# Moving window keys and reciprocal deviations into a PSUM bank as Vector-engine operands, and regrouping the path-choice matmul around that bank

A Trainium2 kernel in raw Bass, reviewed for correctness before it was run.

## The reference

~~~python
import numpy as np
import jax
import jax.numpy as jnp
def _softmax(x, axis=-1):
    return jax.nn.softmax(x, axis=axis)
def _gelu(x):
    return jax.nn.gelu(x, approximate=True)
def _silu(x):
    return jax.nn.silu(x)
def _sigmoid(x):
    return jax.nn.sigmoid(x)
def _layernorm(x, axis=-1, eps=1e-05):
    m = jnp.mean(x, axis=axis, keepdims=True)
    v = jnp.var(x, axis=axis, keepdims=True)
    return (x - m) / jnp.sqrt(v + eps)
def _scatter_add(tgt, idx, src, axis=0):
    return tgt.at[idx].add(src)
def _segment_sum(src, seg, n):
    return jax.ops.segment_sum(src, seg, n)
kernel_name = 'mk_gnn_preln_d2_gnn_r64_59b6d0'
def setup_inputs(seed: int=0):
    np.random.seed(seed)
    _w = jnp.asarray
    def _rec_inputs():
        import jax
        import jax.numpy as jnp
        _gk = jax.random.key(seed)
        x = -0.000202 + 1 * jax.random.normal(jax.random.fold_in(_gk, 1), (100000, 64), jnp.float32)
        src = jax.random.randint(jax.random.fold_in(_gk, 2), (50000,), 0, 100000, jnp.int32)
        dst = jax.random.randint(jax.random.fold_in(_gk, 3), (50000,), 0, 100000, jnp.int32)
        _o = jnp.argsort(dst, stable=True)
        src = src[_o]
        dst = dst[_o]
        edge_attr_32 = -5.16925e-05 + 1.00005 * jax.random.normal(jax.random.fold_in(_gk, 13), (50000, 32), jnp.float32)
        return (x, src, dst, edge_attr_32)
    x, src, dst, edge_attr_32 = _rec_inputs()
    def _L0_gnn_setup():
        import jax, jax.numpy as jnp
        import numpy as np
        N_NODES = 100000
        N_EDGES = 50000
        EDGE_OUT = 32
        HID = 128
        NODE_OUT = 64
        N_GRAPHS = 16
        key = jax.random.key(seed)
        ks = jax.random.split(key, 9)
        x = jax.random.normal(ks[0], (N_NODES, 64), dtype=jnp.float32)
        edge_index = jax.random.randint(ks[1], (2, N_EDGES), 0, N_NODES, dtype=jnp.int64)
        edge_attr = jax.random.normal(ks[2], (N_EDGES, EDGE_OUT), dtype=jnp.float32)
        u = jax.random.normal(ks[3], (N_GRAPHS, 1), dtype=jnp.float32)
        batch = jnp.sort(jax.random.randint(ks[4], (N_NODES,), 0, N_GRAPHS, dtype=jnp.int64))
        d_in = 3 * EDGE_OUT + 1
        W1 = jax.random.normal(ks[5], (d_in, HID), dtype=jnp.float32) / np.sqrt(d_in)
        b1 = jnp.zeros((HID,), dtype=jnp.float32)
        W2 = jax.random.normal(ks[6], (HID, NODE_OUT), dtype=jnp.float32) / np.sqrt(HID)
        b2 = jnp.zeros((NODE_OUT,), dtype=jnp.float32)
        return {'x': x, 'edge_index': edge_index, 'edge_attr': edge_attr, 'u': u, 'batch': batch, 'W1': W1, 'b1': b1, 'W2': W2, 'b2': b2}
    _L0_gnn_all = _L0_gnn_setup()
    _L0_gnn_in = {k: v for k, v in _L0_gnn_all.items() if k in ('u', 'W1', 'b1', 'W2', 'b2')}
    del _L0_gnn_all
    def _L1_gnn_setup():
        import jax, jax.numpy as jnp
        import numpy as np
        N_NODES = 100000
        key = jax.random.key(seed)
        k1, k2, k3, k4, k5 = jax.random.split(key, 5)
        feat = jax.random.normal(k1, (N_NODES, 64), dtype=jnp.float32)
        W = jax.random.normal(k2, (64, 64), dtype=jnp.float32) * 0.125
        b = jax.random.normal(k3, (64,), dtype=jnp.float32) * 0.01
        E = 25000
        src = jax.random.randint(k4, (E,), 0, N_NODES, dtype=jnp.int32)
        dst = jax.random.randint(k5, (E,), 0, N_NODES, dtype=jnp.int32)
        return {'feat': feat, 'W': W, 'b': b, 'src': src, 'dst': dst}
    _L1_gnn_all = _L1_gnn_setup()
    _L1_gnn_in = {k: v for k, v in _L1_gnn_all.items() if k in ('W', 'b')}
    del _L1_gnn_all
    return {'x': x, 'src': src, 'dst': dst, 'edge_attr_32': edge_attr_32, 'L0_gnn_u': _L0_gnn_in['u'], 'L0_gnn_W1': _L0_gnn_in['W1'], 'L0_gnn_b1': _L0_gnn_in['b1'], 'L0_gnn_W2': _L0_gnn_in['W2'], 'L0_gnn_b2': _L0_gnn_in['b2'], 'L1_gnn_W': _L1_gnn_in['W'], 'L1_gnn_b': _L1_gnn_in['b']}
def reference(x, src, dst, edge_attr_32, L0_gnn_u, L0_gnn_W1, L0_gnn_b1, L0_gnn_W2, L0_gnn_b2, L1_gnn_W, L1_gnn_b):
    import jax
    import jax.numpy as jnp
    def _L0_gnn_ref(x, edge_index, edge_attr, u, batch, W1, b1, W2, b2):
        import jax, jax.numpy as jnp
        import numpy as np
        N_NODES = 100000
        N_EDGES = 50000
        EDGE_OUT = 32
        HID = 128
        NODE_OUT = 64
        N_GRAPHS = 16
        N = x.shape[0]
        row = edge_index[0]
        seg_sum = jax.ops.segment_sum(edge_attr, row, num_segments=N)
        seg_max = jax.ops.segment_max(edge_attr, row, num_segments=N)
        cnt = jax.ops.segment_sum(jnp.ones((edge_attr.shape[0], 1), edge_attr.dtype), row, num_segments=N)
        seg_mean = seg_sum / jnp.maximum(cnt, 1.0)
        seg_max = jnp.where(cnt > 0, seg_max, 0.0)
        h = jnp.concatenate([seg_sum, seg_max, seg_mean, u[batch]], axis=1)
        h = jax.nn.relu(h @ W1 + b1)
        return h @ W2 + b2
    def _L1_gnn_ref(feat, W, b, src, dst):
        import jax, jax.numpy as jnp
        import numpy as np
        N_NODES = 100000
        agg = jax.ops.segment_sum(feat[src], dst, num_segments=feat.shape[0])
        h = agg @ W.T + b
        return jax.nn.relu(h)
    edge_index = jnp.stack([src, dst])
    batch0 = jnp.zeros((100000,), jnp.int32)
    h = jnp.maximum(_layernorm(x, axis=-1), 0.0)
    x = x + _L0_gnn_ref(h, edge_index, edge_attr_32, L0_gnn_u, batch0, L0_gnn_W1, L0_gnn_b1, L0_gnn_W2, L0_gnn_b2)
    h = jnp.maximum(_layernorm(x, axis=-1), 0.0)
    x = x + _L1_gnn_ref(h, L1_gnn_W, L1_gnn_b, src, dst)
    return x
_drawn_inputs = setup_inputs
def setup_inputs(seed=0):
    import zlib
    import numpy as np
    out = dict(_drawn_inputs(seed))
    spreads = {'L0_gnn_b1': (0.0, 0.1), 'L0_gnn_b2': (0.0, 0.1)}
    factors = {'L1_gnn_b': 8.0}
    for name, (base, spread) in spreads.items():
        noise = np.random.default_rng([zlib.crc32(name.encode()), seed]).standard_normal(out[name].shape)
        drawn = base * np.exp(spread * noise) if base else spread * noise
        out[name] = jnp.asarray(drawn.astype(out[name].dtype))
    for name, factor in factors.items():
        out[name] = (out[name] * factor).astype(out[name].dtype)
    return out
~~~

## The kernel before

This version passed the check below.

Parts that the change does not touch are left out, as marked.

~~~python
from contextlib import ExitStack
import concourse.bass as bass
from concourse import mybir
F32 = mybir.dt.float32
I32 = mybir.dt.int32
U32 = mybir.dt.uint32
U8 = mybir.dt.uint8
BF16 = mybir.dt.bfloat16
F16 = mybir.dt.float16
ALU = mybir.AluOpType
ACT = mybir.ActivationFunctionType
AX = mybir.AxisListType
P = 128
N = 100000
E = 50000
FE = 32
D = 64
HID = 128
EPS = 1e-5
COLS = 512
POS = P * COLS
BT = 4
BLK = BT * P
BLOCKS = -(-E // BLK)
PAIRS = BLOCKS // 2
STEP = 1024
UNIT = 128
PER = 8
WP = 112
CONST = (126, 127)
AHEAD = 1
REC = 66
KEY = 64
ROW = 4 * REC
GROUPS = 800
SPAN = 12
LAST = BLOCKS * PER
PAD = GROUPS * UNIT
DUMMY = STEP
ROWS = BLOCKS * STEP + DUMMY
HALF_E = E // 2
LOW = 15
SPLIT = 507 * P
LOW_TOP = SPLIT + 255
HIGH_ADD = 2 ** 16 + 256 - SPLIT
BIG = 3.4028e38
XRING = 8
HRING = 2
LEAD = 4
SP_LOADS = (6, 4)
RRING = 4
WRING = 4
ORING = 3
TAIL = 12
SRC_REC, SRC_WIN, SRC_HOT, SRC_EXP, SRC_ADD, SRC_PUT = 1, 3, 5, 6, 7, 9
DST_TAKE, DST_CONV, DST_REC, DST_WIN, DST_HOT, DST_EXP, DST_ADD, DST_PUT = 1, 2, 3, 6, 8, 9, 10, 12
assert BLOCKS % 2 == 0 and N <= BLOCKS * STEP and PAD % STEP == 0
assert HALF_E < 2 ** LOW and LOW_TOP < 255 * 256 and PAD + HIGH_ADD < 2 ** 17
assert BT * REC <= DUMMY // P * D
assert HRING * STEP <= SPAN * GROUPS // 2
def valid(n):
    return 0 <= n < BLOCKS
def build(nc, x, src, dst, edge_attr, u, W1, b1, W2, b2, W, b, src_keys, dst_keys, src_cols, dst_cols, dst_lines, out):
    T = nc.dram_tensor("node_table", [ROWS, D], F32).ap()
    rows_src = nc.dram_tensor("rows_src", [3, POS], F32).ap()
    rows_dst = nc.dram_tensor("rows_dst", [1, POS], F32).ap()
    recs = [nc.dram_tensor(f"records{s}", [(BLOCKS + 1) * BLK, REC], F32).ap() for s in range(2)]
    with ExitStack() as ctx:
        def sb(name, shape, dt=F32):
            return ctx.enter_context(nc.sbuf_tensor(name, shape, dt))
        def ps(name, shape):
            return ctx.enter_context(nc.psum_tensor(name, shape, F32))
        def sem(name):
            return ctx.enter_context(nc.semaphore(name))
        def several(name, k):
            return [sem(f"{name}_{b_}") for b_ in range(k)]
        def two(name):
            return several(name, 2)
        ident = sb("ident", [P, P])
        one = sb("one", [P, P])
        pos_i = sb("pos_i", [P, COLS], I32)
        pos_f = sb("pos_f", [P, COLS])
        next_pos = sb("next_pos", [P, COLS])
        low_i = sb("low_i", [P, COLS], I32)
# ... lines 85 to 90 left out
        shifted = sb("shifted", [P, P + 2])
        node_of_i = sb("node_of_i", [P, STEP], I32)
        node_of = sb("node_of", [P, STEP])
        base_i = sb("base_i", [P, GROUPS], I32)
        group_of = sb("group_of", [P, GROUPS], F16)
# ... lines 96 to 192 left out
        p_e = [[p_t, p_u], [p_t, p_u, p_z[1]]]
        p_d = [[p_m[0]], [p_m[0], p_z[0]]]
        p_s = [(p_t, p_u), p_m]
        s_w = sem("weights_loaded")
        s_const = sem("constants_made")
# ... lines 198 to 213 left out
        s_base = sem("starts_summed")
        s_wrong = sem("wrong_counted")
        s_wsum = sem("wrong_summed")
        s_fast = sem("choice_made")
        table_ok = sem("table_ok")
        s_tail = sem("tail_filled")
        s_tt = two("to_turn")
        s_pt = two("pe_turned")
        s_pw = sem("pe_weights")
        s_flip = sem("flips_counted")
        s_keys = sem("keys_made")
        s_gi = sem("gather_indices_ready")
        s_col = sem("sorted_columns_copied")
        s_row = sem("rows_ready")
        s_rw = sem("rows_written")
        s_wts = sem("weights_ready")
        pool_blocks = sem("pool_blocks")
        pe_blocks = sem("pe_blocks")
        sp_steps = sem("sp_steps")
        s_r0 = sem("r0_ready")
        s_preset = sem("windows_preset")
        s_preset1 = sem("dst_onehots_preset")
        s_start = sem("src_starts_ready")
        gathered = several("gathered", XRING)
        rows_in = two("rows_in")
        scaled, turned, scanned, feats_ok = sem("scaled"), sem("turned"), sem("scanned"), sem("feats_ok")
        z_ok, hid_ok, m_ok = sem("z_ok"), sem("hid_ok"), sem("m_ok")
        copied, keyed = sem("records_copied"), sem("keys_copied")
        rec_out = several("rec_out", RRING)
        win_in = several("win_in", WRING)
        hot_ok, expanded, added = sem("hot_ok"), sem("expanded"), sem("added")
        d_in = [two(f"dense_in{s}") for s in range(2)]
        d_out = [several(f"dense_out{s}", ORING) for s in range(2)]
        tail_in, tail_out = sem("tail_rows_in"), sem("tail_rows_out")
        stat_ok, var_ok, sd_ok, rstd_ok = sem("stat_ok"), sem("var_ok"), sem("sd_ok"), sem("rstd_ok")
        h_ok, ht_ok, hts_ok = sem("h_ok"), sem("ht_ok"), sem("hts_ok")
        g_dense_in, g_dense_ok, g_dense_out = two("g_dense_in"), two("g_dense_ok"), two("g_dense_out")
        g_row_in, g_row_ok, g_sent = two("g_row_in"), two("g_row_ok"), two("g_sent")
        g_pad, g_dst_in, g_rows_stored = sem("g_pad"), sem("g_dst_in"), sem("g_rows_stored")
        g_edge, g_source, g_x = sem("g_edge"), sem("g_source"), sem("g_x")
        g_bits, g_high, g_row = sem("g_bits"), sem("g_high"), sem("g_row")
        g_stat, g_var, g_sd, g_rstd = sem("g_stat"), sem("g_var"), sem("g_sd"), sem("g_rstd")
        g_norm, g_h, g_ht, g_c = sem("g_norm"), sem("g_h"), sem("g_ht"), sem("g_c")
        g_agg, g_carry, g_y, g_rec, g_stored = sem("g_agg"), sem("g_carry"), sem("g_y"), sem("g_rec"), sem("g_stored")
        turn_from, moves = [], 9 * 10 // 2
        for k in range(10, 17):
            turn_from.append(moves % 2)
            moves += 1 + (k - 9)
            turn_from.append(moves % 2)
            moves += 9
        key_tiles = [kb, ka]
        sorted_in, spare = key_tiles[moves % 2], key_tiles[1 - moves % 2]
        block = ctx.enter_context(nc.Block())
        def as_row(c):
            return c.rearrange("(a n) -> a n", a=1)
        def as_rows(c):
            return c.rearrange("(p j) -> p j", j=COLS)
        def win_count(k):
            return sum(16 * PER for j in range(k % WRING, k + 1, WRING))
        def delta(k):
            side, n = divmod(k, BLOCKS)
            return p_d[side][n % len(p_d[side])][:, 0:BT * D].rearrange("p (t d) -> p t d", d=D)
        tail_rows = [ka, kb, ha, hb, tm, td, nodef, gidx_f, dn_f, ds_f, ends, sign_out]
        assert len(tail_rows) == TAIL and TAIL % 2 == 0
        ringed = (PAIRS, PAIRS - TAIL // 2)
        def tail_of(m):
            return tail_rows[m - (BLOCKS - TAIL)][:, :]
        def tail_block(table, m):
            return table[STEP * m:STEP * (m + 1), :].rearrange("(p s) d -> p (s d)", p=P)
        def rows_of(table, k):
            return table[STEP * 2 * k:STEP * (2 * k + 2), :].rearrange("(b p t) d -> p b (t d)", b=2, p=P)
        def looped_rows(table, m):
            return table[bass.ds(STEP * m, STEP), :].rearrange("(q p t) d -> p q (t d)", p=P, t=2)
        def buf_rows(tile, b_=0):
            return tile[:, b_, :].rearrange("p (q r) -> p q r", q=4)
        rec_bytes = [recs[s].rearrange("e r -> (e r)").bitcast(U8) for s in range(2)]
        def window_rows(side, at):
            return rec_bytes[side][bass.ds(at, WP * ROW)].rearrange("(p b) -> p b", b=ROW)
        def rec_rows(side, n):
            return recs[side][BLK * n:BLK * (n + 1), :].rearrange("(p t) r -> p (t r)", t=BT)
        @block.sync
        def _(sp):
# ... lines 296 to 316 left out
            for t in (T, out):
                sp.dma_start(t[BLOCKS * STEP:ROWS, :].rearrange("(p c) d -> p (c d)", p=P), pad_rec[:, :]).then_inc(s_tail, 16)
            def store_row(r, tile, nth):
                sp.wait_ge(s_row, nth)
# ... lines 321 to 325 left out
            def windows(side, m):
# ... lines 327 to 333 left out
                if side == 1 or m == BLOCKS - 1:
                    sp.wait_ge(expanded, g - WRING + 1)
                for q in range(SP_LOADS[side]):
                    sp.dma_start(win[g % WRING][0:WP, q, :].bitcast(U8), window_rows(side, at[q])).then_inc(win_in[g % WRING], 16)
            def load_dense(side, k, table):
                if k >= 2 or side == 1:
# ... lines 340 to 347 left out
            for n in range(BLOCKS + SRC_PUT + 2):
                if n == SRC_WIN:
                    sp.wait_ge(s_preset, WRING)
                    sp.wait_ge(s_tail, 64)
                    sp.wait_ge(s_start, 1)
# ... lines 353 to 414 left out
        def _(pool):
# ... lines 416 to 428 left out
            pool.wait_ge(s_numbers, 1)
            g.iota(limit_i[:, :], [[BLK, GROUPS // PER], [0, PER]], base=(AHEAD + 1) * BLK - 2 * WP, channel_multiplier=0).then_inc(s_numbers, 1)
            pool.wait_ge(s_numbers, 2)
            g.iota(node_of_i[:, :], [[1, STEP]], base=0, channel_multiplier=0).then_inc(s_numbers, 1)
            pool.wait_ge(s_numbers, 3)
            pool.wait_ge(s_keys, 1)
# ... lines 435 to 457 left out
            def gather_attr(n):
                behind = n - LEAD
                for t in range(BT):
                    if t == 0 and n >= XRING:
                        pool.wait_ge(turned, n - XRING + 1)
                    if t == 1 and valid(behind):
                        pool.wait_ge(feats_ok, behind + 1)
                    elif t == 2 and valid(behind - SRC_ADD):
                        pool.wait_ge(added, behind - SRC_ADD + 1)
                    elif t == 3 and valid(behind - SRC_HOT):
                        pool.wait_ge(hot_ok, behind - SRC_HOT + 1)
                    g.indirect_dma_start(
                        out=xa[n % XRING][:, t, 0:FE], out_offset=None, in_=edge_attr,
                        in_offset=bass.IndirectOffsetOnAxis(ap=gi[0][:, BT * n + t:BT * n + t + 1], axis=0)).then_inc(gathered[n % XRING], 16)
            def gather_x(n):
                k = BLOCKS + n
                behind = n - LEAD
                if n < XRING:
                    pool.wait_ge(turned, k - XRING + 1)
                for t in range(BT):
                    if t == 0 and valid(behind):
                        pool.wait_ge(var_ok, behind + 1)
                    elif t == 1 and valid(behind - DST_HOT):
                        pool.wait_ge(hot_ok, BLOCKS + behind - DST_HOT + 1)
                    elif t == 2 and valid(behind):
                        pool.wait_ge(h_ok, behind + 1)
                    elif t == 3 and valid(behind - DST_ADD):
                        pool.wait_ge(added, BLOCKS + behind - DST_ADD + 1)
                    g.indirect_dma_start(
                        out=xa[k % XRING][:, t, :], out_offset=None, in_=T,
                        in_offset=bass.IndirectOffsetOnAxis(ap=gi[1][:, BT * n + t:BT * n + t + 1], axis=0)).then_inc(gathered[k % XRING], 16)
            pool.wait_ge(s_gi, 1)
            for n in range(BLOCKS):
                gather_attr(n)
            for b_ in range(XRING):
                pool.wait_ge(gathered[b_], 16 * BT * len(range(b_, BLOCKS, XRING)))
            pool.wait_ge(s_base, 2)
            for r, t in enumerate(hot1):
                g.tensor_copy(t[96:P, :, :], ident[96:P, CONST[1]:CONST[1] + 1].unsqueeze(2).to_broadcast([P - 96, PER, UNIT])).then_inc(s_preset1, 1)
                pool.wait_ge(s_preset1, r + 1)
            pool.wait_ge(s_fast, 1)
# ... lines 499 to 529 left out
        def _(act):
# ... lines 531 to 566 left out
            for r, t in enumerate(win):
                s.copy(t[96:P, :, 0:D], added_rows[96:P, :].unsqueeze(1).to_broadcast([P - 96, PER, D])).then_inc(s_preset, 1)
                act.wait_ge(s_preset, r + 1)
            def upper_windows(side, m):
# ... lines 571 to 577 left out
                if side == 1 and m < WRING or m >= BLOCKS - DST_WIN:
                    act.wait_ge(expanded, g - WRING + 1)
                for q in range(PER - SP_LOADS[side]):
                    s.dma_start(win[g % WRING][0:WP, SP_LOADS[side] + q, :].bitcast(U8), window_rows(side, at[q])).then_inc(win_in[g % WRING], 16)
            def load_rows(k):
                act.wait_ge(feats_ok, 2 * k - 2)
# ... lines 584 to 633 left out
            def deviation(n):
                act.wait_ge(var_ok, n + 1)
                s.activation(sd[n % 2][:, :], mv[n % 2][:, :, 1], ACT.Sqrt, bias=eps_t[:, :]).then_inc(sd_ok, 1)
            def take_turned(n):
                act.wait_ge(ht_ok, n + 1)
# ... lines 639 to 651 left out
            with act.Else():
                with s.Fori(0, BLOCKS) as n:
                    act.wait_ge(g_var, n + 1)
                    s.activation(sd[0][:, :], mv[0][:, :, 1], ACT.Sqrt, bias=eps_t[:, :]).then_inc(g_sd, 1)
                    act.wait_ge(g_norm, n + 1)
                    for t in range(BT):
# ... lines 658 to 661 left out
        def _(dve):
# ... lines 663 to 678 left out
            def row_of_empty():
                dve.wait_ge(s_w, 192)
                link(v.scalar_tensor_tensor(bias_z[:, :], w1u[:, :], u_s[:, 0:1], b1_s[:, :], ALU.mult, ALU.add))
                v.tensor_scalar(r0[:, :], bias_z[:, :].to_broadcast([P, P]), 0.0, None, ALU.max).then_inc(s_r0, 1)
                v.tensor_scalar(relub[:, :], b_bc[:, :], 0.0, None, ALU.max)
            def weights_turned():
# ... lines 685 to 699 left out
            def bounds(first_node_i):
                link(v.tensor_scalar(low_node_i[:, 0:1], first_node_i, 7, None, ALU.logical_shift_right))
                link(v.tensor_copy(low_node[:, :], low_node_i[:, 0:1]))
                link(v.tensor_scalar(bound_u[:, :], span_f[:, :], low_node[:, 0:1], None, ALU.add))
                v.tensor_scalar(bound[:, :], bound_u[:, :], float(UNIT), UNIT / 2 - 0.5, ALU.mult, ALU.add).then_inc(s_bound, 1)
            def rows_above():
                for k in range(SPAN):
                    v.tensor_scalar(above[:, k, :], group_of[:, :], bound_u[:, k:k + 1], None, ALU.is_gt)
                dve.wait_ge(s_signs, SPAN * 2)
                link(v.tensor_scalar(less[:, 1:SPAN + 1], signs[:, :], 0.5, COLS / 2, ALU.mult, ALU.add))
                v.tensor_tensor(in_group[:, :], less[:, 1:SPAN + 1], less[:, 0:SPAN], ALU.subtract).then_inc(s_above, 1)
            def dst_group_starts():
                dve.wait_ge(s_near, 1)
# ... lines 713 to 719 left out
            def group_starts():
                dve.wait_ge(s_near, 2)
                v.scalar_tensor_tensor(start_row[0][:, :], start_f[:, :], float(ROW), limit[:, :], ALU.mult, ALU.min).then_inc(s_start, 1)
            def group_checks():
                last = LAST
# ... lines 725 to 729 left out
            def beside_turn(t):
# ... lines 731 to 750 left out
                elif t == 11:
                    positions()
            def permute(tile, up, down):
                v.tensor_scalar(tm[:, :].bitcast(I32), tile[:, :], 2 ** down - 1, up, ALU.bitwise_and, ALU.logical_shift_left)
                link(v.tensor_scalar(td[:, :].bitcast(I32), tile[:, :], down, 2 ** up - 1, ALU.logical_shift_right, ALU.bitwise_and))
# ... lines 756 to 770 left out
            def sort(to_turn, turned_by, beside=lambda t: None):
# ... lines 772 to 789 left out
                def exchange_halves(d, of=None, half_of=None, last=False, turned_next=False):
# ... lines 791 to 801 left out
                    step[0] += 1
                    v.tensor_tensor(apart, hlo, hhi, ALU.subtract).then_inc(s_v, 1)
                    v.tensor_tensor(to_lo, lo, hi, ALU.max)
                    v.tensor_tensor(to_hi, lo, hi, ALU.min)
# ... lines 806 to 843 left out
            def decode(side):
                link(v.tensor_scalar(srcs_i[:, :], sorted_in[:, :].bitcast(I32), 2 ** LOW - 1, None, ALU.bitwise_and))
                link(v.scalar_tensor_tensor(gidx_f[:, :], half_a[:, :], float(HALF_E), srcs_i[:, :], ALU.mult, ALU.add))
                v.tensor_scalar(gidx_f[:, :], gidx_f[:, :], float(E - 1), None, ALU.min).then_inc(s_tt[side], 1)
                link(v.tensor_scalar(node_i[:, :].bitcast(U32), sorted_in[:, :].bitcast(U32), LOW, None, ALU.logical_shift_right))
                v.tensor_scalar(nodef[:, :], node_i[:, :], -1.0, float(LOW_TOP), ALU.mult, ALU.add)
# ... lines 850 to 857 left out
            def prepare(side, ka, kb):
# ... lines 859 to 875 left out
                if side == 0:
# ... lines 877 to 879 left out
                    link(v.scalar_tensor_tensor(kb[:, :], ka[:, :], -1.0, next_pos[:, :], ALU.mult, ALU.add))
                    v.reciprocal(ha[:, :], kb[:, :]).then_inc(s_tt[side], 1)
                    dve.wait_ge(s_tt[side], 19)
                    v.tensor_scalar(hb[:, :], ha[:, :], -1.0, 1.0, ALU.mult, ALU.add).then_inc(s_row, 1)
                link(v.tensor_tensor(ka[:, :], nodef[:, :], dummy_f[:, :], ALU.subtract))
                v.tensor_tensor(ka[:, :], ka[:, :], ends[:, :], ALU.mult)
                link(v.scalar_tensor_tensor(kb[:, :], nodef[:, :], 1.0, ends[:, :], ALU.add, ALU.mult))
# ... lines 887 to 890 left out
                    to_columns(sx, p_t)
                    link(to_columns(rn[side], p_u))
            dve.wait_ge(s_src, 16)
            encode()
            v.tensor_copy(rowmax[:, :], psign[:, :]).then_inc(s_keys, 1)
            sort(s_tt[0], s_pt[0], beside_turn)
            decode(0)
            link(v.tensor_copy(low_node_i[:, 1:2], nodef[:, 0:1]))
            bounds(low_node_i[:, 1:2])
            prepare(0, sorted_in, spare)
            link(v.memset(carry[:, :], 0.0))
            def scale_attr(n):
                dve.wait_ge(gathered[n % XRING], 16 * BT * (n // XRING + 1))
                v.tensor_tensor(xa[n % XRING][:, :, FE:2 * FE], xa[n % XRING][:, :, 0:FE],
                                share[:, BT * n:BT * (n + 1)].unsqueeze(2).to_broadcast([P, BT, FE]), ALU.mult).then_inc(scaled, 1)
            def scans(n):
                dve.wait_ge(turned, n + 1)
                if n % 2 == 0:
                    dve.wait_ge(rows_in[n // 2 % 2], 48 * (n // 4 + 1))
                if n >= 1:
                    dve.wait_ge(feats_ok, n)
                f, c, at = feats[n % 2], c_rows[n // 2 % 2], BLK * (n % 2)
                first = carry[:, 0:1] if n == 0 else feats[(n - 1) % 2][:, BLK - 1:BLK]
                v.tensor_tensor_scan(f[0:64, :], c[0:64, at:at + BLK], p_g[n % 2][0:64, :], first[0:64],
                                     ALU.mult, ALU.add)
                v.tensor_tensor_scan(f[64:96, :], c[64:96, at:at + BLK], p_g[n % 2][0:32, :], first[64:96],
                                     ALU.min, ALU.max).then_inc(feats_ok, 1)
            def onehots(side, m):
                k = BLOCKS * side + m
                if side == 1 and m < HRING:
                    dve.wait_ge(s_preset1, HRING)
                elif side == 1:
                    dve.wait_ge(expanded, k - HRING + 1)
                dve.wait_ge(win_in[k % WRING], win_count(k))
                v.scalar_tensor_tensor(hots[side][m % HRING][0:WP, :, :],
                                       win[k % WRING][0:WP, :, KEY:KEY + 1].to_broadcast([WP, PER, UNIT]), -float(STEP * m),
                                       node_of[0:WP, :].rearrange("p (s n) -> p s n", n=UNIT), ALU.add, ALU.is_equal).then_inc(hot_ok, 1)
            def add_dense(side, m):
                k, pair_, b_ = BLOCKS * side + m, m // 2, m % 2
                dve.wait_ge(expanded, k + 1)
                if pair_ >= ringed[side]:
                    if m == 2 * ringed[side]:
                        dve.wait_ge(tail_in, 16 * TAIL)
                    v.scalar_tensor_tensor(tail_of(m), p_e[side][m % len(p_e[side])][:, :], 0.0, tail_of(m),
                                           ALU.max, ALU.add).then_inc(added, 1)
                    return
                if b_ == 0:
                    dve.wait_ge(d_in[side][pair_ % 2], 16 * (pair_ // 2 + 1))
                    if pair_ >= ORING:
                        dve.wait_ge(d_out[side][pair_ % ORING], 16 * (pair_ // ORING))
                to = p_e[side][m % len(p_e[side])]
                if side == 0:
                    ins = v.tensor_tensor(dout[pair_ % ORING][:, b_, :], to[:, :], din[pair_ % 2][:, b_, :], ALU.add)
                else:
                    ins = v.scalar_tensor_tensor(dout[pair_ % ORING][:, b_, :], to[:, :], 0.0, din[pair_ % 2][:, b_, :], ALU.max, ALU.add)
                ins.then_inc(added, 1)
            def less_constant(n):
                dve.wait_ge(m_ok, n + 1)
                v.tensor_tensor(rec[n % RRING][:, :, 0:D], delta(n), c_neg[:, :].unsqueeze(1).to_broadcast([P, BT, D]), ALU.add).then_inc(copied, 1)
            dve.wait_ge(s_cast, 2)
            dve.wait_ge(s_near, 1)
            dve.wait_ge(s_col, 1)
            scale_attr(0)
            scale_attr(1)
            for n in range(BLOCKS + SRC_ADD):
                if valid(n):
                    scans(n)
                if valid(n - SRC_ADD):
                    add_dense(0, n - SRC_ADD)
                if valid(n + 2):
                    scale_attr(n + 2)
                if valid(n - SRC_HOT):
                    onehots(0, n - SRC_HOT)
                if valid(n - SRC_REC):
                    less_constant(n - SRC_REC)
                if n == 1:
                    rows_above()
                if n == 9:
                    dve.wait_ge(s_dcols, 16)
                    permute(gi[1], 3, 7)
                    v.tensor_copy(rowmax[:, :], eps_t[:, :]).then_inc(s_drows, 1)
                if n == 3:
                    group_starts()
                if n == 10:
                    dst_group_starts()
                if n == 13:
                    group_checks()
                if n == 15:
                    v.reduce_sum(wrong1[:, :], wrong[:, :], AX.X).then_inc(s_wrong, 1)
                if n == 17:
                    dve.wait_ge(s_wsum, 1)
                    v.tensor_scalar(fast[:, :], p_m[1][0:1, 0:1], 0.0, None, ALU.is_equal).then_inc(s_fast, 1)
            dve.wait_ge(table_ok, 1)
            dve.wait_ge(s_fast, 1)
            links = step[0]
            with dve.If(dve.value_load(fast[0:1, 0:1], min_val=0, max_val=1)):
                def moments(n):
                    k = BLOCKS + n
                    dve.wait_ge(gathered[k % XRING], 16 * BT * (k // XRING + 1))
                    for t in range(BT):
                        last = v.bn_stats(stat[n % 2][:, t, :], xa[k % XRING][:, t, :])
                    last.then_inc(stat_ok, 1)
                    dve.wait_ge(stat_ok, n + 1)
                    for t in range(BT):
                        last = v.bn_aggr(mv[n % 2][:, t, :], stat[n % 2][:, t, :])
                    last.then_inc(var_ok, 1)
                def normalize(n):
                    dve.wait_ge(sd_ok, n + 1)
                    v.reciprocal(rstd[n % 2][:, :], sd[n % 2][:, :]).then_inc(rstd_ok, 1)
                    dve.wait_ge(rstd_ok, n + 1)
                    for t in range(BT):
                        last = v.tensor_scalar(hn[n % 2][:, t, :], xa[(BLOCKS + n) % XRING][:, t, :], mv[n % 2][:, t, 0:1], rstd[n % 2][:, t:t + 1],
                                               ALU.subtract, ALU.mult)
                    last.then_inc(h_ok, 1)
                for n in range(BLOCKS + DST_ADD):
                    if valid(n):
                        moments(n)
                    if valid(n - DST_HOT):
                        onehots(1, n - DST_HOT)
                    if valid(n):
                        normalize(n)
                    if valid(n - DST_ADD):
                        add_dense(1, n - DST_ADD)
            with dve.Else():
                step[0] = links
                dve.wait_ge(s_col, 2)
                def dense(side, row):
                    def step(n):
                        dve.wait_ge(g_dense_in[side], 16 * (n + 1))
                        v.tensor_tensor(dout[0][:, 0, :].rearrange("p (q d) -> p q d", d=D),
                                        din[0][:, 0, :].rearrange("p (q d) -> p q d", d=D),
                                        row[:, :].unsqueeze(1).to_broadcast([P, 2 * BT, D]), ALU.add).then_inc(g_dense_ok[side], 1)
                        dve.wait_ge(g_dense_out[side], 16 * (n + 1))
                        v.tensor_copy(rowmax[:, :], eps_t[:, :])
                    with v.Fori(0, BLOCKS - 1) as n:
                        step(n)
                    step(BLOCKS - 1)
                def stage_rows(side):
                    with v.Fori(0, BLOCKS) as n:
                        dve.wait_ge(g_row_in[side], 16 * (n + 1))
                        v.tensor_copy(whole[:, :, :], rec[0][:, :, 0:D])
                        v.tensor_copy(stage_i[:, :], sx[:, bass.ds(BT * n, BT)]).then_inc(g_row_ok[side], 1)
                        dve.wait_ge(g_sent[side], 16 * BT * (n + 1))
# ... lines 1034 to 1048 left out
                with v.Fori(0, BLOCKS) as n:
# ... lines 1050 to 1053 left out
                    dve.wait_ge(g_bits, n + 1)
                    v.scalar_tensor_tensor(srow_a[:, :], source_i[:, :], -STEP, srow_a[:, :], ALU.bitwise_and, ALU.bitwise_or).then_inc(g_high, 1)
                    dve.wait_ge(g_high, n + 1)
                    v.tensor_tensor(source_i[:, :], srow_a[:, :], srow_b[:, :], ALU.bitwise_or).then_inc(g_row, 1)
# ... lines 1058 to 1066 left out
                    dve.wait_ge(g_sd, n + 1)
                    v.reciprocal(rstd[0][:, :], sd[0][:, :]).then_inc(g_rstd, 1)
                    dve.wait_ge(g_rstd, n + 1)
                    v.scalar_tensor_tensor(nmr[0][:, :], mv[0][:, :, 0], -1.0, rstd[0][:, :], ALU.mult, ALU.mult).then_inc(g_norm, 1)
                    dve.wait_ge(g_ht, n + 1)
                    v.tensor_copy(rowmax[:, :], eps_t[:, :])
# ... lines 1073 to 1078 left out
                    v.scalar_tensor_tensor(whole[:, :, :], p_m[0][:, 0:BT * D].rearrange("p (t d) -> p t d", d=D), 0.0,
                                           relub[:, :].unsqueeze(1).to_broadcast([P, BT, D]),
                                           ALU.max, ALU.subtract).then_inc(g_rec, 1)
                    dve.wait_ge(g_stored, 16 * (n + 1))
                    v.tensor_copy(rowmax[:, :], eps_t[:, :])
# ... lines 1084 to 1087 left out
        def _(pe):
# ... lines 1089 to 1121 left out
            def index_turns(side):
                pe.wait_ge(s_tt[side], 15)
                turn_columns(p_t, gidx_f).then_inc(s_pt[side], 1)
                pe.wait_ge(s_tt[side], 16)
                mm(p_u[:, 258:259], shifted[:, 0:P], side_out[:, 0:1], start=True, stop=True)
                mm(p_u[:, 259:260], shifted[:, 2:P + 2], side_out[:, 1:2], start=True, stop=True).then_inc(s_pt[side], 1)
            sort_turns(s_tt[0], s_pt[0], between_turns)
            index_turns(0)
            pe.wait_ge(s_tt[0], 17)
            tr(p_u[0:1, 0:P], rowmax[:, :], ident[:, :]).then_inc(s_pt[0], 1)
            pe.wait_ge(s_tt[0], 18)
            mm(p_u[:, 256:257], pmax[0:1, 0:P], one[0:1, 0:1], start=True, stop=True).then_inc(s_pt[0], 1)
            pe.wait_ge(s_tt[0], 19)
            turn_columns(p_u, ha).then_inc(s_pt[0], 1)
# ... lines 1136 to 1140 left out
            def turn_attr(n):
# ... lines 1142 to 1144 left out
                for t in range(BT):
                    last = tr(p_g[n % 2][0:2 * FE, t::BT], xa[n % XRING][:, t, :], ident[:, :])
                last.then_inc(turned, 1)
            def layer1(n):
                pe.wait_ge(feats_ok, n + 1)
                mm(p_z[n % 2][:, :], w1_s[:, :], feats[n % 2][:, :], start=True, stop=True).then_inc(z_ok, 1)
            def layer2(n):
                pe.wait_ge(hid_ok, n + 1)
                if n >= 1:
                    pe.wait_ge(copied, n)
                for t in range(BT):
                    last = mm(p_m[0][:, D * t:D * (t + 1)], hid[n % 2][:, P * t:P * (t + 1)], w2_s[:, :], start=True, stop=True)
                last.then_inc(m_ok, 1)
            def expand(side, m):
                k = BLOCKS * side + m
                ring = p_e[side]
                to = ring[m % len(ring)]
                if side == 1 or m >= 2:
                    pe.wait_ge(added, max(k - len(ring) + 1, BLOCKS * side))
                stream(to, BLK)
                pe.wait_ge(hot_ok, k + 1)
                for s in range(PER):
                    last = mm(to[:, D * s:D * (s + 1)], hots[side][m % HRING][:, s, :], win[k % WRING][:, s, 0:D], start=True, stop=True)
                last.then_inc(expanded, 1)
            def stream(bank, width):
                mm(bank[:, 0:width], one[:, :], one[:, :].unsqueeze(1).to_broadcast([P, width // P, P]), start=True, stop=True)
            turn_attr(0)
            for n in range(BLOCKS + SRC_EXP):
                if valid(n + 1):
                    turn_attr(n + 1)
                if n == 2:
                    sum_starts(0, 2)
                if n == 17:
                    pe.wait_ge(s_wrong, 1)
                    mm(p_m[1][0:1, 0:1], wrong1[:, 0:1], one[:, 0:1], start=True, stop=True).then_inc(s_wsum, 1)
                if valid(n - SRC_EXP):
                    expand(0, n - SRC_EXP)
                if valid(n - 1):
                    layer2(n - 1)
                if valid(n):
                    layer1(n)
            pe.wait_ge(s_fast, 1)
            with pe.If(pe.value_load(fast[0:1, 0:1], min_val=0, max_val=1)):
                def turn_h(n):
                    pe.wait_ge(h_ok, n + 1)
                    for h in range(2):
                        last = tr(p_g[n % 2][:, P * h:P * (h + 1)], hn[n % 2][:, 2 * h:2 * h + 2, :].rearrange("p t d -> p (t d)"), ident[:, :])
                    last.then_inc(ht_ok, 1)
                def conv(n):
                    k = BLOCKS + n
                    pe.wait_ge(hts_ok, n + 1)
                    pe.wait_ge(copied, max(k - 1, BLOCKS))
                    for h in range(2):
                        last = mm(p_d[1][n % 2][:, P * h:P * (h + 1)], agg[n % 2][:, P * h:P * (h + 1)], wd[:, :, :].rearrange("p t d -> p (t d)"),
                                  start=True, stop=True)
                    last.then_inc(m_ok, 1)
                for n in range(BLOCKS + DST_EXP):
                    if valid(n - DST_EXP):
                        expand(1, n - DST_EXP)
                    if valid(n - DST_EXP) and valid(n - DST_EXP + 1):
                        pe.wait_ge(added, max(BLOCKS + n - DST_EXP + 1 - len(p_e[1]) + 1, BLOCKS))
                        stream(p_e[1][(n - DST_EXP + 1) % len(p_e[1])], BLK // 2)
                    if valid(n - DST_CONV):
                        conv(n - DST_CONV)
                    if valid(n):
                        turn_h(n)
            with pe.Else():
# ... lines 1212 to 1216 left out
                with nc.tensor.Fori(0, BLOCKS) as n:
                    pe.wait_ge(g_h, n + 1)
                    pe.sem_inc(pe_blocks, 1)
                    for t in range(BT):
                        last = tr(p_g[0][0:D, t::BT], hn[0][:, t, :], ident[:, :])
                    last.then_inc(g_ht, 1)
                    pe.wait_ge(g_agg, n + 1)
                    for t in range(BT):
                        last = mm(p_m[0][:, D * t:D * (t + 1)], gagg[0:D + 1, t::BT], wb_s[:, :], start=True, stop=True)
                    last.then_inc(g_y, 1)
_INS = ['x', 'src', 'dst', 'edge_attr_32', 'L0_gnn_u', 'L0_gnn_W1', 'L0_gnn_b1', 'L0_gnn_W2', 'L0_gnn_b2',
        'L1_gnn_W', 'L1_gnn_b']
def kernel(**inputs):
# ... lines 1230 to 1233 left out
    laid = {name: _np.ascontiguousarray(inputs[name]) for name in _INS}
    padded = _np.zeros((BLOCKS * STEP, D), _np.float32)
    padded[:N] = laid['x']
    laid['x'] = _np.ascontiguousarray(padded.reshape(BLOCKS, PER, P, D).transpose(0, 2, 1, 3)).reshape(BLOCKS * STEP, D)
# ... lines 1238 to 1252 left out
    for name, a in laid.items():
        arrays[f"in_{name}_dram"] = a
        args.append(nc.dram_tensor(f"in_{name}_dram", a.shape, _mybir.dt.from_np(a.dtype), kind="ExternalInput").ap())
    args.append(nc.dram_tensor("out_dram", (ROWS, D), _mybir.dt.float32, kind="ExternalOutput").ap())
# ... lines 1257 to 1261 left out
~~~

## The change

The Vector engine's one-hot compare and its layer-norm scaling should each read only one stream from SBUF, so that they stop competing with GpSimd's gather descriptor generation for the shared port. The eight window keys of a block are therefore copied first into a two-slot strip of `p_m[1]`. `1/sd` is likewise written into a second strip of that bank, and both are read back as broadcast operands of `scalar_tensor_tensor`. The matmul that sums `wrong1` uses the same bank, so its request, its result and its read are drawn together at `n == 15`, with the Vector engine waiting in between.

~~~diff
--- before.py
+++ after.py
@@ -53,8 +53,9 @@
 ORING = 3
 TAIL = 12
 SRC_REC, SRC_WIN, SRC_HOT, SRC_EXP, SRC_ADD, SRC_PUT = 1, 3, 5, 6, 7, 9
 DST_TAKE, DST_CONV, DST_REC, DST_WIN, DST_HOT, DST_EXP, DST_ADD, DST_PUT = 1, 2, 3, 6, 8, 9, 10, 12
+KEY_AT, RSTD_AT = 416, 448
 assert BLOCKS % 2 == 0 and N <= BLOCKS * STEP and PAD % STEP == 0
 assert HALF_E < 2 ** LOW and LOW_TOP < 255 * 256 and PAD + HIGH_ADD < 2 ** 17
 assert BT * REC <= DUMMY // P * D
 assert HRING * STEP <= SPAN * GROUPS // 2
@@ -238,8 +239,9 @@
         rows_in = two("rows_in")
         scaled, turned, scanned, feats_ok = sem("scaled"), sem("turned"), sem("scanned"), sem("feats_ok")
         z_ok, hid_ok, m_ok = sem("z_ok"), sem("hid_ok"), sem("m_ok")
         copied, keyed = sem("records_copied"), sem("keys_copied")
+        keys_up = sem("window_keys_in_psum")
         rec_out = several("rec_out", RRING)
         win_in = several("win_in", WRING)
         hot_ok, expanded, added = sem("hot_ok"), sem("expanded"), sem("added")
         d_in = [two(f"dense_in{s}") for s in range(2)]
@@ -914,17 +916,23 @@
                 v.tensor_tensor_scan(f[0:64, :], c[0:64, at:at + BLK], p_g[n % 2][0:64, :], first[0:64],
                                      ALU.mult, ALU.add)
                 v.tensor_tensor_scan(f[64:96, :], c[64:96, at:at + BLK], p_g[n % 2][0:32, :], first[64:96],
                                      ALU.min, ALU.max).then_inc(feats_ok, 1)
+            def key_at(k):
+                return p_m[1][0:WP, KEY_AT + PER * (k % 2):KEY_AT + PER * (k % 2 + 1)]
+            def keys_to_psum(side, m):
+                k = BLOCKS * side + m
+                dve.wait_ge(win_in[k % WRING], win_count(k))
+                v.tensor_copy(key_at(k), win[k % WRING][0:WP, :, KEY]).then_inc(keys_up, 1)
             def onehots(side, m):
                 k = BLOCKS * side + m
                 if side == 1 and m < HRING:
                     dve.wait_ge(s_preset1, HRING)
                 elif side == 1:
                     dve.wait_ge(expanded, k - HRING + 1)
-                dve.wait_ge(win_in[k % WRING], win_count(k))
+                dve.wait_ge(keys_up, k + 1)
                 v.scalar_tensor_tensor(hots[side][m % HRING][0:WP, :, :],
-                                       win[k % WRING][0:WP, :, KEY:KEY + 1].to_broadcast([WP, PER, UNIT]), -float(STEP * m),
+                                       key_at(k).unsqueeze(2).to_broadcast([WP, PER, UNIT]), -float(STEP * m),
                                        node_of[0:WP, :].rearrange("p (s n) -> p s n", n=UNIT), ALU.add, ALU.is_equal).then_inc(hot_ok, 1)
             def add_dense(side, m):
                 k, pair_, b_ = BLOCKS * side + m, m // 2, m % 2
                 dve.wait_ge(expanded, k + 1)
@@ -956,8 +964,10 @@
                 if valid(n):
                     scans(n)
                 if valid(n - SRC_ADD):
                     add_dense(0, n - SRC_ADD)
+                if valid(n - SRC_HOT):
+                    keys_to_psum(0, n - SRC_HOT)
                 if valid(n + 2):
                     scale_attr(n + 2)
                 if valid(n - SRC_HOT):
                     onehots(0, n - SRC_HOT)
@@ -976,9 +986,8 @@
                 if n == 13:
                     group_checks()
                 if n == 15:
                     v.reduce_sum(wrong1[:, :], wrong[:, :], AX.X).then_inc(s_wrong, 1)
-                if n == 17:
                     dve.wait_ge(s_wsum, 1)
                     v.tensor_scalar(fast[:, :], p_m[1][0:1, 0:1], 0.0, None, ALU.is_equal).then_inc(s_fast, 1)
             dve.wait_ge(table_ok, 1)
             dve.wait_ge(s_fast, 1)
@@ -995,15 +1004,18 @@
                         last = v.bn_aggr(mv[n % 2][:, t, :], stat[n % 2][:, t, :])
                     last.then_inc(var_ok, 1)
                 def normalize(n):
                     dve.wait_ge(sd_ok, n + 1)
-                    v.reciprocal(rstd[n % 2][:, :], sd[n % 2][:, :]).then_inc(rstd_ok, 1)
+                    up = p_m[1][:, RSTD_AT + BT * (n % 2):RSTD_AT + BT * (n % 2 + 1)]
+                    v.reciprocal(up, sd[n % 2][:, :]).then_inc(rstd_ok, 1)
                     dve.wait_ge(rstd_ok, n + 1)
                     for t in range(BT):
-                        last = v.tensor_scalar(hn[n % 2][:, t, :], xa[(BLOCKS + n) % XRING][:, t, :], mv[n % 2][:, t, 0:1], rstd[n % 2][:, t:t + 1],
-                                               ALU.subtract, ALU.mult)
+                        last = v.scalar_tensor_tensor(hn[n % 2][:, t, :], xa[(BLOCKS + n) % XRING][:, t, :], mv[n % 2][:, t, 0:1],
+                                                      up[:, t:t + 1].to_broadcast([P, D]), ALU.subtract, ALU.mult)
                     last.then_inc(h_ok, 1)
                 for n in range(BLOCKS + DST_ADD):
+                    if valid(n - DST_HOT):
+                        keys_to_psum(1, n - DST_HOT)
                     if valid(n):
                         moments(n)
                     if valid(n - DST_HOT):
                         onehots(1, n - DST_HOT)
@@ -1173,15 +1185,15 @@
                 if valid(n + 1):
                     turn_attr(n + 1)
                 if n == 2:
                     sum_starts(0, 2)
-                if n == 17:
-                    pe.wait_ge(s_wrong, 1)
-                    mm(p_m[1][0:1, 0:1], wrong1[:, 0:1], one[:, 0:1], start=True, stop=True).then_inc(s_wsum, 1)
                 if valid(n - SRC_EXP):
                     expand(0, n - SRC_EXP)
                 if valid(n - 1):
                     layer2(n - 1)
+                if n == 15:
+                    pe.wait_ge(s_wrong, 1)
+                    mm(p_m[1][0:1, 0:1], wrong1[:, 0:1], one[:, 0:1], start=True, stop=True).then_inc(s_wsum, 1)
                 if valid(n):
                     layer1(n)
             pe.wait_ge(s_fast, 1)
             with pe.If(pe.value_load(fast[0:1, 0:1], min_val=0, max_val=1)):
~~~

## The check

The check is the build for the chip, then a run in the instruction-level simulator with its race detector on. The run must end, and the outputs must be finite and agree with the reference within bounds. The ways it can end:

A. it passes
B. a data race: two accesses to the same memory (SBUF, PSUM or DRAM) that nothing orders, a PSUM bank conflict among them
C. a semaphore race: a wait that different increments can meet, or an increment or clear that is not ordered with a wait and can change what the wait sees
D. deadlock or hang: instructions wait on each other for ever, whether the build finds the cycle, the simulator stops, or the run times out
E. NaN or inf turns up in an output or on the way
F. wrong values: finite, but they differ from the reference by more than the check allows
G. a read of memory that was never written or still holds another tile's data, or an access out of bounds
H. the build refuses the kernel: no space, an operand or instruction that the hardware rules do not allow, or a check of the builder such as low-precision accumulation
I. the chip stops the program with an error

## The review, before the run

**PSUM bank `p_m[1]` (highest risk).** The shown uses are these:
- DVE writes and reads keys at columns 416..431.
- DVE writes and reads `1/sd` at columns 448..455.
- PE writes `p_m[1][0:1, 0:1]`, which DVE then reads.
- `p_s = [(p_t, p_u), p_m]` suggests that the dst start sums also used the bank earlier.

The Trainium skill's PSUM page says two engines in one bank and quadrant collide even at disjoint columns, so order matters more than offsets.
- The dst start sums come first. DVE passes `dve.wait_ge(s_near, 1)` before the loop and `s_near` 2 at `n == 3`, while the first key copy is at `n == 5`.
- At `n == 15` DVE issues `keys_to_psum(0, 10)`, `onehots(0, 10)`, `less_constant(14)` and `reduce_sum(...).then_inc(s_wrong, 1)`. It then stops at `dve.wait_ge(s_wsum, 1)`. PE's matmul follows `pe.wait_ge(s_wrong, 1)`, and the next key copy is at `n == 16`. No DVE access can overlap the matmul.
- The matmul's `start=True` clears written bits, not data. Keys for block 10 are already consumed and keys for block 11 are not yet written.
- In the fast branch PE uses `p_m[0]`, `p_z`, `p_t`, `p_u` and `p_g`, so `p_m[1]` belongs to DVE alone.

**Deadlock at `n == 15`.** Before `s_wrong`, DVE needs `m_ok` 15 for `less_constant(14)`. PE raises that in `layer2(14)`, which now precedes the `s_wrong` wait. PE's printed waits in trip 15 before that point are:
- `hot_ok` 10 (DVE `n == 14`),
- `added` 8 (DVE `n == 14`),
- `copied` 14 (DVE `n == 14`),
- `hid_ok` 15 (from `layer1(14)`).

DVE's `scans(15)` needs `turned` 16 and `add_dense(0, 8)` needs `expanded` 9. Both come from PE `n == 14`. `layer1(15)` waits behind the matmul, but nothing in DVE `n == 15` needs it. No cycle.

**Earlier `win_in` waits.** On side 0 the wait only passes ahead of `scale_attr(n + 2)`. Window `n - 5` belongs to trip `n - 2` of the loaders. On side 1 it passes ahead of `moments(n)`, and window `n - 8` also belongs to loader trip `n - 2`, which needs at most about `var_ok` `n - 1`. Safe.

**Counts.** `keys_up` rises once per block, `k = BLOCKS * side + m`, and the wait is `k + 1`. Side 0 gives 98 and the fast path 196. One engine alone increments it.

**Key slot reuse.** Slot `k % 2` is rewritten two blocks later. On side 0, `add_dense(0, n - 7)` waits for the expand that consumed one-hots `n - 7`, before keys `n - 5` are written. On side 1, the wait `keys_up >= k` covers a copy issued after `onehots` of `k - 2`, in order on DVE. `1/sd` alternates in the same way, with `rstd_ok` guarding the read after the write.

**Window ring.** PE reads `win` after `hot_ok`. DVE issues the one-hots only after the key copy, which waited for all `win_in` counts. A reload follows `expand(k - 4)`, which implies that the key copy has finished.

**Operands.** Each `scalar_tensor_tensor` has exactly one PSUM tensor, within the one-PSUM-input limit on the PSUM page, and the PSUM writes are fp32. `key_at(k).unsqueeze(2).to_broadcast([WP, PER, UNIT])` is 112×8×128 and matches `node_of`. `win[...][0:WP, :, KEY]` is 112×8. All operands start at partition 0.

**Initialisation and numerics.** All 112 key rows and all 128 `1/sd` rows are written before they are read. An fp32 copy is exact, and `(xa - mean) * rstd` keeps its order. The slow path still writes SBUF `rstd[0]`.

**Choice flag.** `s_fast` comes two trips earlier. Readers wait on it and nothing shown rewrites `fast`.

**Least trust.** The allocated width of `p_m[1]` is not shown, and column 455 must exist. A 512-column bank fits the slicing `[:, 0:BT * D]` and the sharing with `p_z` in `p_d`. Unseen ScalarE use of that bank is the other small doubt.

A 88%, B 4%, C 1%, D 2%, E 0.5%, F 1.5%, G 1%, H 1.5%, I 0.5%.

Forecast: A.

## The result

The version passed the check. It also gave the right result on a Trainium2 chip.

## An earlier try

An earlier version of this change deadlocked:

~~~text
DeadlockException: Deadlock detected!
simulate(): machine quiescent with 41 timeline(s) still parked — deadlock:
  core 0 I-12348: parked on SemWait { wait: SyncWait { sync_type: semaphore, id: 120, ant_name: Some("wrong_summed"), wait_mode: sem_ge_imm, wait_value: Some(1), wait_reg: None }, receive_overhead_ns: 7 }
  core 0 I-12351: parked on DeviceAcquire { device: Engine { engine: DVE, component: WAIT_STAGE }, role: OTHER, parts: DeviceParts { mask: 65535, mode: 0 } }
  core 0 I-17366: parked on DeviceAcquire { device: Engine { engine: PE, component: WAIT_STAGE }, role: OTHER, parts: DeviceParts { mask: 65535, mode: 0 } }
  core 0 I-17366: parked on SemWait { wait: SyncWait { sync_type: semaphore, id: 156, ant_name: Some("feats_ok"), wait_mode: sem_ge_imm, wait_value: Some(17), wait_reg: None }, receive_overhead_ns: 29 }
  core 0 I-17368: parked on DeviceAcquire { device: Engine { engine: PE, component: WAIT_STAGE }, role: OTHER, parts: DeviceParts { mask: 65535, mode: 0 } }
  core 0 I-17369: parked on DeviceAcquire { device: Engine { engine: PE, component: WAIT_STAGE }, role: OTHER, parts: DeviceParts { mask: 65535, mode: 0 } }
[cut]
~~~

From that version to this one:

~~~diff
--- before.py
+++ after.py
@@ -1180,25 +1180,25 @@
                 last.then_inc(expanded, 1)
             def stream(bank, width):
                 mm(bank[:, 0:width], one[:, :], one[:, :].unsqueeze(1).to_broadcast([P, width // P, P]), start=True, stop=True)
             turn_attr(0)
             for n in range(BLOCKS + SRC_EXP):
                 if valid(n + 1):
                     turn_attr(n + 1)
                 if n == 2:
                     sum_starts(0, 2)
-                if n == 17:
-                    pe.wait_ge(s_wrong, 1)
-                    mm(p_m[1][0:1, 0:1], wrong1[:, 0:1], one[:, 0:1], start=True, stop=True).then_inc(s_wsum, 1)
                 if valid(n - SRC_EXP):
                     expand(0, n - SRC_EXP)
                 if valid(n - 1):
                     layer2(n - 1)
+                if n == 15:
+                    pe.wait_ge(s_wrong, 1)
+                    mm(p_m[1][0:1, 0:1], wrong1[:, 0:1], one[:, 0:1], start=True, stop=True).then_inc(s_wsum, 1)
                 if valid(n):
                     layer1(n)
             pe.wait_ge(s_fast, 1)
             with pe.If(pe.value_load(fast[0:1, 0:1], min_val=0, max_val=1)):
                 def turn_h(n):
                     pe.wait_ge(h_ok, n + 1)
                     for h in range(2):
                         last = tr(p_g[n % 2][:, P * h:P * (h + 1)], hn[n % 2][:, 2 * h:2 * h + 2, :].rearrange("p t d -> p (t d)"), ident[:, :])
                     last.then_inc(ht_ok, 1)
~~~

## Which parts matter

Each of these was run through the same check:

- the change without its part at lines 999 to 1006 (from `v.reciprocal(rstd[n % 2][:, :], sd[n % 2][:, :]).then_inc(rstd_ok, 1)`) of the kernel before: deadlocked ("DeadlockException: Deadlock detected! / simulate(): machine quiescent with 56 timeline(s) still parked — deadlock: /   core 0 I-13819: parked on SemWait { wait: SyncWait { sync_type: semaphore, id: 162, ant_name: Some("window_keys_in_psum"), wait_mode: sem_ge_imm, wait_value: Some(99), wait_reg: None }, receive_overhead_ns: 7 }")
- the change without its part at lines 1177 to 1184 (from `if n == 17:`) of the kernel before: deadlocked ("DeadlockException: Deadlock detected! / simulate(): machine quiescent with 41 timeline(s) still parked — deadlock: /   core 0 I-12348: parked on SemWait { wait: SyncWait { sync_type: semaphore, id: 120, ant_name: Some("wrong_summed"), wait_mode: sem_ge_imm, wait_value: Some(1), wait_reg: None }, receive_overhead_ns: 7 }")

## Why

**The DVE and PE rendezvous at trip 15.** This is where the order decides between a pass and a deadlock. DVE now stops at `dve.wait_ge(s_wsum, 1)` directly after `v.reduce_sum(...).then_inc(s_wrong, 1)`. PE's matmul must therefore be reachable using only what DVE issued before that wait.

- *Upper bound.* The earlier try left the matmul at PE's `n == 17`. On PE, `layer1(16)` in trip 16 stands before it and waits for `feats_ok` 17. `scans` raises `feats_ok` once per block, so 17 needs `scans(16)`, which DVE issues in trip 16, after the `s_wsum` wait. DVE waits for a matmul behind `layer1(16)`, and `layer1(16)` waits for a scan behind DVE's wait. The log shows both ends: `wrong_summed` with value 1 and `feats_ok` with value 17. The run that left out the PE part deadlocked on the same `wrong_summed` wait.
- *Lower bound.* Before `reduce_sum`, DVE's trip 15 runs `less_constant(14)`, which waits for `m_ok` 15. That comes from `layer2(14)`, in PE's trip 15. The new matmul stands after `layer2(n - 1)`. Moving it to `n == 15` but keeping its old place, above `expand` and `layer2`, would make PE wait for `s_wrong` before `layer2(14)` and DVE wait for `layer2(14)` before `s_wrong`: another deadlock (not run).
- *The other printed waits on DVE in between.* `expand(0, 9)` needs `hot_ok` 10 and `added` 8. `layer2(14)` needs `copied` 14. DVE gives all three in trip 14.

**The shared bank.** DVE writes and reads columns 416 to 431 of `p_m[1]`, and PE writes its column 0. The skill's PSUM page says two engines in one bank and quadrant collide even at disjoint columns, so column offsets alone do not prevent a collision. With the old wait at `n == 17`, the one-hots of trips 16 and 17 and the key copy of trip 17 would have had no printed order against the matmul (not run). Now `s_wrong` stands after trip 15's key copy and one-hots, and `s_wsum` before trip 16's copy.

**Key counts.** `keys_up` rises once per block and `onehots` waits for `k + 1`. Side 0 gives `BLOCKS` = 98. The run without the part at lines 999 to 1006 lost `keys_to_psum(1, n - DST_HOT)` and stopped on `window_keys_in_psum` with value 99, which is `onehots(1, 0)`. That run also reverted the reciprocal, but the stop concerns only the key call. It says nothing for or against the deviation strip.

**Key slots.** Slot `k % 2` is overwritten two blocks later.
- On side 0, `add_dense(0, n - 7)` waits for the expansion of block `n - 7`, which itself waited for that block's one-hots. Only then are the keys of `n - 5` written.
- On side 1, the one-hots of `k - 1` wait for `keys_up` to reach `k`. That copy was issued after the one-hots of `k - 2`, so in-order DVE completion closes it.

**Reciprocal strip.** `up` alternates by `n % 2`, and `dve.wait_ge(rstd_ok, n + 1)` stands between its write and its reads. The new instruction still subtracts the mean and then multiplies, all in fp32. The slow branch keeps SBUF `rstd[0]`.

**Operands.** No changed instruction takes more than one tensor input from PSUM. The PSUM page says a second PSUM tensor would be read as zeros without an error.

**Not settled.** Other uses of `p_m[1]`, its declared width and the side-0 loader waits lie in lines left out. That all these hold together is shown by the passing run and not by the printed code.

## On a chip

This version also gave the right result on a Trainium2 chip, so correctness there is observed for the path that was run. Neither run reports time, so whether the Vector engine now competes less with GpSimd for the shared SBUF port rests on the skill's SBUF page and not on a measurement.

## The review in hindsight

The forecast was right. The deciding step was the `n == 15` trace: "PE raises that in `layer2(14)`, which now precedes the `s_wrong` wait", together with "`layer1(15)` waits behind the matmul, but nothing in DVE `n == 15` needs it." These two lines check that nothing DVE needs before `s_wrong` stands behind the matmul. The review's list of `hot_ok` 10, `added` 8, `copied` 14 and `hid_ok` 15 checks the other side, PE's printed waits before it. The earlier try shows that this place decides between a pass and a deadlock.

The `keys_up` count of 98 for side 0 also agrees with the run that stopped at 99.

One step was thinner than the rest. The earlier `win_in` wait on side 1 was closed with "needs at most about `var_ok` `n - 1`", with no line quoted. The trip arithmetic there, block `n - 8` loaded at trip `n - 2`, does follow from `DST_WIN` and `DST_HOT`. The run did not stop there, but the `var_ok` bound rests on lines left out and was not counted out like the others.

## What to carry to other kernels

When a wait for another engine's answer is moved earlier in a software pipeline, list everything the other engine must do before it answers, and check that whatever those items need from the waiting engine is issued before the wait. The answer has an earliest and a latest legal place, and a trip number alone does not fix it: its position inside the trip counts too. When small operands move into a PSUM bank that another engine still writes, order by bank and quadrant, because disjoint columns do not prevent a collision.
